# A change to a kernel

A Trainium2 kernel in Tile. Each change is traced through the code before it is run; then its result is given, and at the end why.

## The inputs

The reference program's inputs, by name, type and shape:

~~~text
x: float32 [2, 256, 256]
ctx_1024: float32 [2, 4096, 256]
mask_1x1xSxS2_if1: int32 [1, 1, 256, 4096]
mask_SxS2_ff0: float32 [256, 4096]
L0_xattn_Wq: float32 [256, 256]
L0_xattn_bq: float32 [256]
L0_xattn_Wk: float32 [256, 256]
L0_xattn_bk: float32 [256]
L0_xattn_Wv: float32 [256, 256]
L0_xattn_bv: float32 [256]
L0_xattn_Wo: float32 [256, 256]
L0_xattn_bo: float32 [256]
L0_attn_norm_w: float32 [256]
L0_attn_in_w: float32 [1024, 256]
L0_attn_in_b: float32 [1024]
L0_attn_dwa_k: float32 [512, 1, 4]
L0_attn_dwa_b: float32 [512]
L0_attn_A: float32 [512, 16]
L0_attn_Bm: float32 [16, 512]
L0_attn_sym_k: float32 [512, 1, 9]
L0_attn_sym_b: float32 [512]
L0_attn_pw_w: float32 [512, 512]
L0_attn_pw_b: float32 [512]
L0_attn_ha_w: float32 [256, 512]
L0_attn_ha_b: float32 [256]
L0_attn_hb_w: float32 [256, 512]
L0_attn_hb_b: float32 [256]
L0_attn_fuse_w: float32 [512, 512]
L0_attn_fuse_b: float32 [512]
L0_attn_out_w: float32 [256, 512]
L0_attn_out_b: float32 [256]
L0_ffn_ln1_g: float32 [256]
L0_ffn_ln1_b: float32 [256]
L0_ffn_w1: float32 [1024, 256]
L0_ffn_b1: float32 [1024]
L0_ffn_ln2_g: float32 [1024]
L0_ffn_ln2_b: float32 [1024]
L0_ffn_w2: float32 [256, 1024]
L0_ffn_b2: float32 [256]
L1_xattn_Wq: float32 [256, 256]
L1_xattn_bq: float32 [256]
L1_xattn_Wk: float32 [256, 256]
L1_xattn_bk: float32 [256]
L1_xattn_Wv: float32 [256, 256]
L1_xattn_bv: float32 [256]
L1_attn_Wq: float32 [256, 1024]
L1_attn_Wk: float32 [256, 1024]
L1_attn_Wv: float32 [256, 1024]
L1_attn_Wo: float32 [1024, 256]
L1_ffn_expert_embeddings: float32 [8, 256]
L1_ffn_first_linear: float32 [8, 512, 256]
L1_ffn_second_linear: float32 [8, 256, 512]
~~~

## The kernel

This version passes the check below. Parts that the changes do not touch are left out, as marked.

~~~python
from contextlib import ExitStack
import numpy as np
import concourse.bass as bass
import concourse.tile as tile
from concourse import mybir
from concourse.masks import make_identity
from concourse._compat import with_exitstack
F32 = mybir.dt.float32
BF16 = mybir.dt.bfloat16
I32 = mybir.dt.int32
AF = mybir.ActivationFunctionType
ALU = mybir.AluOpType
AX = mybir.AxisListType
P = 128
B = 2
S = 256
NTOK = B * S
NT = NTOK // P
D = 256
S2 = 4096
NKC = S2 // P
BIG = 3.0e38
ROUND = 12582912.0
C_ROT, C_TRI, C_CAUS = 0, 128, 256
C_COS, C_SIN, C_IOTA, C_LT, C_OWN = 384, 640, 896, 960, 1024
C_END = 1032
def interleave(*gens):
    live = list(gens)
    while live:
        for g in list(live):
            try:
                next(g)
            except StopIteration:
                live.remove(g)
class Kernel:
    def __init__(self, tc, T, out, ctx):
        self.tc, self.nc, self.T, self.out, self.ctx = tc, tc.nc, T, out, ctx
        nc = self.nc
        self.pers = ctx.enter_context(tc.tile_pool(name="pers", bufs=1))
        self.sm = ctx.enter_context(tc.tile_pool(name="sm", bufs=4))
        pers = self.pers
        self.x = pers.tile([P, NT, D], F32, name="x")
        self.xn = pers.tile([P, NT, D], F32, name="xn")
        self.xnT = pers.tile([P, 2, NTOK], F32, name="xnT")
        nc.sync.dma_start(self.x, T["x"].rearrange("b (t p) d -> p (b t) d", p=P))
        self.cst = pers.tile([P, C_END], F32, name="cst")
        nc.sync.dma_start(self.cst, T["cst"])
        self.ident = pers.tile([P, P], F32, name="ident")
        make_identity(nc, self.ident)
        self.identb = pers.tile([P, P], BF16, name="identb")
        nc.vector.tensor_copy(self.identb, self.ident)
        self.ones = pers.tile([P, P], F32, name="ones")
        nc.gpsimd.memset(self.ones, 1.0)
        self.nhalf = pers.tile([P, NT], F32, name="nhalf")
        nc.gpsimd.memset(self.nhalf, -0.5)
        self.flip = 0
    def open_psum(self, ones, twos, accs=0):
        es = ExitStack()
        self.ps1, self.ps2, self.ps3 = (
            es.enter_context(self.tc.tile_pool(name=f"{n}{ones}", bufs=k, space=bass.MemoryType.PSUM)) if k else None
            for n, k in (("ps1", ones), ("ps2", twos), ("ps3", accs))
        )
        return es
    def bank(self, name):
        return self.ps1.tile([P, 512], F32, name=name, tag="ps1")
    def bank2(self, name):
        return self.ps2.tile([P, 2, 512], F32, name=name, tag="ps2")
    def evac(self, out, in_):
        self.flip ^= 1
        if self.flip:
            self.nc.vector.tensor_copy(out, in_)
        else:
            self.nc.scalar.copy(out, in_)
    def bcast_load(self, dst, src):
        n = src.shape[0]
        self.nc.sync.dma_start(dst, src.rearrange("(o n) -> o n", o=1).to_broadcast([P, n]))
    def rstd(self, out, var, eps):
        nc = self.nc
        n = var.shape[1]
        ve = self.sm.tile([P, NT], F32, name="ve", tag="ve")
        nc.vector.tensor_scalar(ve[:, :n], var, eps, None, ALU.add)
        nc.gpsimd.tensor_tensor(out, ve[:, :n], self.nhalf[:, :n], ALU.pow)
    def layernorm(self, dst, src, eps=1e-5):
        nc = self.nc
        mv = self.sm.tile([P, NT, 2], F32, name="mv", tag="mv")
        for t in range(NT):
            st = self.sm.tile([P, 6], F32, name="bst", tag="bst")
            nc.vector.bn_stats(st, src[:, t, :])
            nc.vector.bn_aggr(mv[:, t, :], st)
        rs = self.sm.tile([P, NT], F32, name="rs", tag="rs")
# ... lines 91 to 95 left out
    def to_T(self, dst, src, scale=None):
        nc = self.nc
        for c in range(2):
            ps = self.bank("psT")
            for t in range(NT):
                nc.tensor.transpose(ps[:, t * P : (t + 1) * P], src[:, t, c * P : (c + 1) * P], self.ident)
            if scale is None:
                self.evac(dst[:, c, :], ps)
            else:
                nc.vector.tensor_scalar(dst[:, c, :], ps, scale[:, c : c + 1], None, ALU.mult)
    def project_T(self, w, m, rhs, nk, emit, width=NTOK):
        for i in range(m):
            ps = self.bank("psP")
            for k in range(nk):
                self.nc.tensor.matmul(ps[:, :width], lhsT=w(k, i), rhs=rhs[:, k, :], start=k == 0, stop=k == nk - 1)
            emit(i, ps[:, :width])
    def l0_xattn(self):
        nc, T, tc = self.nc, self.T, self.tc
        H, HD, VD, QK = 16, 16, 17, S2 // 4
        NP = H // 2
        es = ExitStack()
        a1 = es.enter_context(tc.tile_pool(name="a1", bufs=1))
        a2 = es.enter_context(tc.tile_pool(name="a2", bufs=2))
        wq = a1.tile([P, 2, NP, P], F32, name="wq4")
        nc.sync.dma_start(wq, T["x0_wq"])
        w = a1.tile([P, 2, 2, D], F32, name="wkv")
        nc.sync.dma_start(w, T["x0_wkv"])
        bias = a1.tile([P, 18], F32, name="bqk0")
        nc.sync.dma_start(bias, T["x0_b"])
        bq, bk, own = bias[:, 0:8], bias[:, 8:16], bias[:, 16:18]
        def load_ctx(b):
            src = T["ctxT"][b].rearrange("p a (r c) -> p a r c", r=4)
            tiles = {}
            for c in range(2):
                for k in range(2):
                    t = a1.tile([P, 4, 512], F32, name="ctx0", tag="ctx0", bufs=4)
                    nc.sync.dma_start(t, src[:, k, :, c * 512 : (c + 1) * 512])
                    tiles[k, c] = t
            return tiles
        ctx = {0: load_ctx(0)}
        madd = a1.tile([P, 2, S2], BF16, name="madd")
        any_ = a1.tile([P, 2], F32, name="any")
        for qc in range(2):
            for c in range(4):
                ks = slice(c * 1024, (c + 1) * 1024)
                mi = a2.tile([P, 1024], I32, name="mi", tag="p", bufs=6)
# ... lines 142 to 148 left out
        ps = self.bank("psA")[:, 0:S]
        for qc in range(2):
            nc.tensor.matmul(
                ps[:, qc * P : (qc + 1) * P], lhsT=any_[:, qc : qc + 1].to_broadcast([P, P]), rhs=self.ident,
                start=True, stop=True,
            )
        oab = a1.tile([P, 2, S], F32, name="oab")
        for i in range(2):
            nc.vector.tensor_scalar(oab[:, i], ps, own[:, i : i + 1], None, ALU.mult)
        some = a1.tile([P, S], F32, name="some")
        nc.vector.tensor_scalar(some, ps, 1.0, None, ALU.mult)
        none = a1.tile([P, S], F32, name="none")
        nc.vector.tensor_scalar(none, ps, 0.5, 3.0e38, ALU.is_lt, ALU.mult)
        bv = a1.tile([P, D], F32, name="bv")
        self.bcast_load(bv, T["x0_bv"])
        wo = a1.tile([P, 2, D], F32, name="wo")
        nc.sync.dma_start(wo, T["x0_wo"])
        bo = a1.tile([P, D], F32, name="bo")
        self.bcast_load(bo, T["x0_bo"])
        sel = a1.tile([P, VD], F32, name="sel")
        nc.sync.dma_start(sel, T["x0_sel"])
        oneb = a1.tile([P, P], BF16, name="oneb")
        nc.vector.memset(oneb, 1.0)
        split = [a1.tile([P, 4, 4, 32], BF16, name=f"split{i}") for i in range(2)]
        for t in split:
            nc.vector.memset(t, 0.0)
        addT = a1.tile([P, 8, 2, S], BF16, name="addT")
        keep = a1.tile([P, 8, 2, S], BF16, name="keep")
        def make_masks():
            for j in range(8):
                mi = a2.tile([P, 4, S], I32, name="mi", tag="p", bufs=6)
                nc.gpsimd.dma_start(mi, T["x0_maskT"][:, j])
                nc.vector.tensor_scalar(addT[:, j], mi[:, 0:2], 0, -BIG, ALU.is_equal, ALU.mult)
                nc.vector.tensor_tensor(addT[:, j], addT[:, j], some.unsqueeze(1).to_broadcast([P, 2, S]), ALU.mult)
                nc.vector.tensor_scalar(keep[:, j], mi[:, 2:4], 0, 3.0e38, ALU.not_equal, ALU.mult)
                nc.vector.tensor_tensor(keep[:, j], keep[:, j], none.unsqueeze(1).to_broadcast([P, 2, S]), ALU.max)
                yield
        def project_q(u, qz):
            b, hp = divmod(u, NP)
            ps = self.bank("psQ")[:, 0:S]
            for k in range(2):
                nc.tensor.matmul(
                    ps, lhsT=wq[:, k, hp, :], rhs=self.xnT[:, k, b * S : (b + 1) * S], start=k == 0, stop=k == 1
                )
            nc.vector.scalar_tensor_tensor(
                qz, ps.unsqueeze(1).to_broadcast([P, 2, S]), bq[:, hp : hp + 1], oab, ALU.add, ALU.mult
            )
        def project_k(u, kT, c):
            b, hp = divmod(u, NP)
            ps = self.bank("psK")
            for k in range(2):
                for r in range(4):
                    nc.tensor.matmul(
                        ps[32 * r : 32 * r + 32], lhsT=w[:, 0, k, 32 * hp : 32 * hp + 32], rhs=ctx[b][k, c][:, r],
                        start=k == 0, stop=k == 1, tile_position=(0, 32 * r),
                    )
            nc.scalar.activation(kT[:, c * 512 : (c + 1) * 512], ps, AF.Identity, bias=bk[:, hp : hp + 1])
        def project_v(b, j):
            n = 4 * H * VD
            vf = a1.tile([P, n + 16], F32, name="v", tag="v", bufs=9)
            v = vf[:, :n].rearrange("p (r h s) -> p r h s", r=4, h=H)
# ... lines 210 to 224 left out
        def take_max(u, mx, msh):
            nm = self.sm.tile([P, 4], F32, name="nm0", tag="nm0")
            nc.vector.tensor_reduce(nm, mx, AX.X, ALU.max, negate=True)
            sp = split[u % 2]
            for i in range(3):
                nc.vector.tensor_copy(sp[:, :, :, i], nm.unsqueeze(2).to_broadcast([P, 4, 4]))
                if i < 2:
                    rest = self.sm.tile([P, 4], F32, name="rest", tag="rest")
                    nc.vector.tensor_tensor(rest, nm, sp[:, :, 0, i], ALU.subtract)
                    nm = rest
            ps = self.bank("psM")
            for i in range(4):
                nc.tensor.matmul(
                    ps[:, i * P : (i + 1) * P], lhsT=sp[:, i].rearrange("p r c -> p (r c)"), rhs=self.identb,
                    start=True, stop=True,
                )
            nc.scalar.copy(msh, ps)
        def max_part(st, qz, kT, par, qc, c, a):
            cs = slice(c * 512, (c + 1) * 512)
            for i in range(2):
                rows = slice(64 * a + 32 * i, 64 * a + 32 * i + 32)
                nc.tensor.matmul(
                    st[:, i, :], lhsT=qz[rows, par, qc * P : (qc + 1) * P], rhs=kT[rows, cs],
                    start=True, stop=True, tile_position=(rows.start, 0),
                )
        def max_out(st, mx, par, qc, c, a):
            junk = a2.tile([P, 2, 512], BF16, name="junk", tag="junk", bufs=1)
            add = madd[:, qc, a * 2048 : (a + 1) * 2048].rearrange("p (r k) -> p r k", r=2)
            nc.vector.tensor_tensor_reduce(
                out=junk, in0=st, in1=add[:, :, c * 512 : (c + 1) * 512], scale=1.0, scalar=-3.4e38,
                op0=ALU.add, op1=ALU.max, accum_out=mx[:, 2 * par + qc, 2 * c + a : 2 * c + a + 1],
            )
        def weights_part(st, qz, kT, msh, r, j, p):
            rows = slice(32 * r, 32 * r + 32)
            nc.tensor.matmul(
                st, lhsT=oneb[32 * r : 32 * r + 3, :], rhs=msh[32 * r : 32 * r + 3, :], start=r > 1, stop=False,
                tile_position=(32 * r, 0),
            )
            nc.tensor.matmul(
                st, lhsT=kT[rows, j * P : (j + 1) * P], rhs=qz[rows].rearrange("p h q -> p (h q)"),
                start=False, stop=True, tile_position=(32 * r, 0),
            )
            nc.scalar.activation(p[:, :, r % 2, :], st.rearrange("p (h q) -> p h q", h=2), AF.Exp)
        def mask_part(p, j):
            pf = p.rearrange("p h r q -> p h (r q)")
            kf = keep[:, j].rearrange("p r q -> p (r q)")
            nc.vector.tensor_tensor(pf, pf, kf.unsqueeze(1).to_broadcast([P, 2, 2 * S]), ALU.min)
        def weigh(av, vf, ps, hp, j):
            for par in range(2):
                for r in range(4):
                    o = (r * H + 2 * hp + par) * VD
                    nc.tensor.matmul(
                        av[32 * r : 32 * r + 32, par, :], lhsT=vf[:, o : o + 32],
                        rhs=ps[r // 2][:, par, r % 2, :],
                        start=j == 0 and par == 0, stop=j == 7, tile_position=(0, 32 * r), skip_group_check=True,
                    )
        def collect(av, cxo, hp):
            avs = a2.tile([P, 2, S], F32, name="avs", tag="avs", bufs=1)
            nc.scalar.copy(avs, av)
            yield
            ps = self.bank("psC").rearrange("p (n s) -> p n s", n=4)
            for par in range(2):
                for qc in range(2):
                    nc.tensor.matmul(
                        ps[:, 2 * par + qc, 0:VD], lhsT=avs[:, par, qc * P : (qc + 1) * P], rhs=sel,
                        start=True, stop=True,
                    )
            rc = self.sm.tile([P, 4], F32, name="rc0", tag="rc0")
            nc.vector.reciprocal(rc, ps[:, :, HD])
            for par in range(2):
                nc.vector.tensor_tensor(
                    cxo[:, :, 2 * hp + par, :], ps[:, 2 * par : 2 * par + 2, 0:HD],
                    rc[:, 2 * par : 2 * par + 2].unsqueeze(2).to_broadcast([P, 2, HD]), ALU.mult,
                )
        def project_out(b, cxo):
            for qc in range(2):
                t = 2 * b + qc
                cf = cxo[:, qc].rearrange("p h s -> p (h s)")
                nc.vector.tensor_tensor(cf, cf, bv, ALU.add)
                ps = self.bank("psX")[:, 0:D]
                for k in range(2):
                    nc.tensor.transpose(ps[:, k * P : (k + 1) * P], cf[:, k * P : (k + 1) * P], self.ident)
                cT = a2.tile([P, 2, P], F32, name="cT", tag="cT")
                nc.scalar.copy(cT.rearrange("p a b -> p (a b)"), ps)
                ps = self.bank("psO")[:, 0:D]
                for k in range(2):
                    nc.tensor.matmul(ps, lhsT=cT[:, k, :], rhs=wo[:, k, :], start=k == 0, stop=k == 1)
                nc.vector.tensor_tensor(self.x[:, t, :], self.x[:, t, :], bo, ALU.add)
                nc.vector.tensor_tensor(self.x[:, t, :], self.x[:, t, :], ps, ALU.add)
                yield
        NU = B * NP
        kT, qz, mx, msh, av, vf, cxo, pt = {}, {}, {}, {}, {}, {}, {}, {}
        def prepare(u):
            kT[u] = a1.tile([P, QK], F32, name="kT", tag="kT", bufs=4)
            qz[u] = a1.tile([P, 2, S], F32, name="qz", tag="qz", bufs=4)
            project_q(u, qz[u])
            yield
            for c in range(2):
                project_k(u, kT[u], c)
                yield
        interleave(prepare(0))
        slow = [make_masks()]
        for g in range(8 * NU + 11):
# ... lines 328 to 335 left out
            if 1 <= w8 <= 8:
                vf[1, w8 - 1] = project_v(1, w8 - 1)
            for s in list(slow):
                if next(s, slow) is slow:
                    slow.remove(s)
            s1 = None
            if u < NU:
                par, qc, c = i // 4, (i // 2) % 2, i % 2
                if i == 0:
                    mx[u] = self.sm.tile([P, 4, 4], F32, name="mx0", tag="mx0")
                s1 = (par, qc, c)
            u2, j = divmod(g - 9, 8)
            s2 = 0 <= u2 < NU
            if i == 0 and 0 <= u - 1 < NU:
                msh[u - 1] = a2.tile([P, 2 * S], BF16, name="msh", tag="msh")
                take_max(u - 1, mx[u - 1], msh[u - 1])
            p2 = [a2.tile([P, 2, 2, S], F32, name="p", tag="p", bufs=6) for _ in range(2)] if s2 else None
            sT = {}
            if s2:
                for r in range(2):
                    sT[r] = self.bank("sT")
                    nc.tensor.matmul(
                        sT[r], lhsT=self.identb, rhs=addT[:, j, r].unsqueeze(1).to_broadcast([P, 2, S]),
                        start=True, stop=False,
                    )
            for a in (1, 0):
                if s1:
                    st = self.bank2("st")
                    max_part(st, qz[u], kT[u], *s1, a)
                if s2:
                    for r in range(2 * (1 - a), 2 * (1 - a) + 2):
                        weights_part(sT.get(r) if r < 2 else self.bank("sT"), qz[u2], kT[u2], msh[u2], r, j, p2[1 - a])
                if s1:
                    max_out(st, mx[u], *s1, a)
            if s2:
                mask_part(p2[1], j)
                pt[u2, j] = p2
            u3, j3 = divmod(g - 10, 8)
            if 0 <= u3 < NU:
                b3, hp3 = divmod(u3, NP)
                if j3 == 0:
                    av[u3] = self.ps3.tile([P, 2, S], F32, name="av", tag="av")
                    if hp3 == 0:
                        cxo[b3] = a2.tile([P, 2, H, HD], F32, name="cxo", tag="cxo")
                weigh(av[u3], vf[b3, j3], pt.pop((u3, j3)), hp3, j3)
                if j3 == 7:
                    slow.append(collect(av[u3], cxo[b3], hp3))
                    if hp3 == NP - 1:
                        interleave(*slow)
                        slow = [project_out(b3, cxo[b3])]
        interleave(*slow)
        es.close()
    def open_ring(self):
        self.ring = self.ctx.enter_context(self.tc.tile_pool(name="ring", bufs=24, side="right"))
    def slot(self, name, shape):
        n = int(np.prod(shape))
        assert n <= 1024
        t = self.ring.tile([P, 1024], F32, name=name, tag="w")[:, :n]
        if len(shape) == 2:
            t = t.rearrange("p (a b) -> p a b", a=shape[0])
        elif len(shape) == 3:
            t = t.rearrange("p (a b c) -> p a b c", a=shape[0], b=shape[1])
        return t
    def load(self, src):
        t = self.slot("w", src.shape[1:])
        self.nc.sync.dma_start(t, src)
        return t
    def load_rows(self, src):
        t = self.slot("w", src.shape)
        self.bcast_load(t, src)
        return t
    def l0_attn(self):
        nc, T, tc = self.nc, self.T, self.tc
        es = ExitStack()
        b1 = es.enter_context(tc.tile_pool(name="b1", bufs=1))
        w_in = [self.load(T["a0_in"][:, k]) for k in range(2)]
        cw = b1.tile([P, 88], F32, name="cw")
# ... lines 413 to 418 left out
        aw = b1.tile([P, 4, 16], F32, name="aw")
        nc.sync.dma_start(aw, T["a0_A"])
        bm = b1.tile([16, 512], F32, name="bm")
# ... lines 422 to 426 left out
        out_b = b1.tile([P, D], F32, name="out_b")
        self.bcast_load(out_b, T["a0_out_b"])
        self.layernorm(self.xn, self.x)
        h = b1.tile([P, NT, D], F32, name="h")
        mv = self.sm.tile([P, NT, 2], F32, name="mv", tag="mv")
        ms = self.sm.tile([P, NT], F32, name="ms", tag="ms")
        for t in range(NT):
            st = self.sm.tile([P, 6], F32, name="bst", tag="bst")
# ... lines 435 to 438 left out
        rs = self.sm.tile([P, NT], F32, name="rs", tag="rs")
# ... lines 440 to 442 left out
        hT = b1.tile([P, 2, NTOK], F32, name="hT")
        self.to_T(hT, h, scale=nw)
        PAD = 4
        val = b1.tile([P, 4, B, S + 2 * PAD], F32, name="val")
        nc.gpsimd.memset(val[:, :, :, 0:PAD], 0.0)
        nc.gpsimd.memset(val[:, :, :, PAD + S :], 0.0)
        gate = b1.tile([P, 4, NTOK], F32, name="gate")
        def in_out(i, ps):
            if i < 4:
                nc.scalar.activation(
                    val[:, i, :, PAD : PAD + S], ps.rearrange("p (b s) -> p b s", b=B), AF.Identity,
                    bias=in_b[:, 4 + i : 5 + i],
                )
            else:
                nc.scalar.activation(gate[:, i - 4, :], ps, AF.Sigmoid, bias=in_b[:, i - 4 : i - 3])
        self.project_T(lambda k, i: w_in[k][:, ((i + 4) % 8) * P : ((i + 4) % 8 + 1) * P], 8, hT, 2, in_out)
        def conv(name, taps, n, bias, off):
            y = b1.tile([P, 4, B, S], F32, name=name)
            for c in range(4):
                nc.vector.tensor_scalar(
                    y[:, c], val[:, c, :, off : off + S], taps[:, c, 0:1], bias[:, c : c + 1], ALU.mult, ALU.add
                )
                for k in range(1, n):
                    nc.vector.scalar_tensor_tensor(
                        y[:, c], val[:, c, :, off + k : off + k + S], taps[:, c, k : k + 1], y[:, c],
                        ALU.mult, ALU.add,
                    )
            return y.rearrange("p c b s -> p c (b s)")
        ya = conv("ya", dwa, 4, dwa_b, PAD - 1)
        yb = conv("yb", sym, 9, sym_b, 0)
        ps = self.bank("psA")
        for k in range(4):
            nc.tensor.matmul(ps[:16, :], lhsT=aw[:, k, :], rhs=ya[:, k, :], start=k == 0, stop=k == 3)
        a16 = b1.tile([16, 1, NTOK], F32, name="a16")
        nc.scalar.copy(a16[:, 0, :], ps[:16, :])
        a2 = b1.tile([P, 4, NTOK], F32, name="a2t")
        self.project_T(lambda k, i: bm[:, i * P : (i + 1) * P], 4, a16, 1, lambda i, ps: self.evac(a2[:, i, :], ps))
        cat = b1.tile([P, 4, NTOK], F32, name="cat")
        def ha_out(i, ps):
            nc.scalar.activation(cat[:, i, :], ps, AF.Identity, bias=ha_b[:, i : i + 1])
        self.project_T(lambda k, i: w_ha[:, k, i * P : (i + 1) * P], 2, a2, 4, ha_out)
        sg = b1.tile([P, 4, NTOK], F32, name="sg")
# ... lines 485 to 487 left out
        pw = b1.tile([P, 4, NTOK], F32, name="pw")
        def pw_out(i, ps):
            nc.scalar.activation(pw[:, i, :], ps, AF.Identity, bias=pw_b[:, i : i + 1])
        self.project_T(lambda k, i: w_pw[k // 2][:, k % 2, i * P : (i + 1) * P], 4, sg, 4, pw_out)
        def hb_out(i, ps):
            nc.scalar.activation(cat[:, 2 + i, :], ps, AF.Identity, bias=hb_b[:, i : i + 1])
        self.project_T(lambda k, i: w_hb[:, k, i * P : (i + 1) * P], 2, pw, 4, hb_out)
        y = b1.tile([P, 4, NTOK], F32, name="y")
        def fuse_out(i, ps):
            nc.vector.scalar_tensor_tensor(y[:, i, :], ps, fuse_b[:, i : i + 1], gate[:, i, :], ALU.add, ALU.mult)
        self.project_T(lambda k, i: w_fu[k // 2][:, k % 2, i * P : (i + 1) * P], 4, cat, 4, fuse_out)
        for t in range(NT):
# ... lines 500 to 504 left out
            tmp = self.sm.tile([P, D], F32, name="tmp", tag="tmp", bufs=2)
# ... lines 506 to 509 left out
    def quantize_weight(self, pool, w, n, name):
        nc = self.nc
        tot = self.sm.tile([P, len(w)], F32, name="tot", tag="tot")
# ... lines 513 to 516 left out
        ps = self.bank("psW")
# ... lines 518 to 521 left out
        mean = pool.tile([P, 1], F32, name=f"mean_{name}")
        nc.vector.tensor_scalar(mean, ps[:, 0:1], 1.0 / n, 1e-5, ALU.mult, ALU.max)
        sc = self.sm.tile([P, 1], F32, name="wsc", tag="wsc")
        nc.vector.reciprocal(sc, mean)
        outs = []
        for i, t in enumerate(w):
            q = pool.tile([P] + list(t.shape[1:]), BF16, name=f"q_{name}_{i}")
# ... lines 529 to 533 left out
    def quantize_act(self, q, h, mean, fac):
        nc = self.nc
        am = self.sm.tile([P, 1], F32, name="am", tag="am")
        nc.vector.tensor_reduce(am, h, AX.X, ALU.max, apply_absolute_value=True)
        nc.vector.tensor_scalar(am, am, 1e-5, None, ALU.max)
        sc = self.sm.tile([P, 1], F32, name="asc", tag="asc")
        nc.vector.reciprocal(sc, am)
        nc.vector.tensor_scalar(sc, sc, 127.0, None, ALU.mult)
        nc.vector.tensor_scalar(fac, am, mean, 1.0 / 127.0, ALU.mult, ALU.mult)
        nc.vector.tensor_scalar(h, h, sc, 127.0, ALU.mult, ALU.min)
        nc.vector.tensor_scalar(h, h, -128.0, ROUND, ALU.max, ALU.add)
        nc.vector.tensor_scalar(q, h, -ROUND, None, ALU.add)
    def l0_ffn(self):
        nc, T, tc = self.nc, self.T, self.tc
        H = 1024
        es = ExitStack()
        f1 = es.enter_context(tc.tile_pool(name="f1", bufs=1))
        f2 = es.enter_context(tc.tile_pool(name="f2", bufs=2))
        w1 = [self.load(T["f0_w1"][:, k]) for k in range(2)]
        w2 = [self.load(T["f0_w2"][:, 4 * k : 4 * k + 4]) for k in range(2)]
        g1 = f1.tile([P, D], F32, name="g1")
        self.bcast_load(g1, T["f0_g1"])
        be1 = f1.tile([P, D], F32, name="be1")
        self.bcast_load(be1, T["f0_be1"])
        b2 = f1.tile([P, D], F32, name="b2")
# ... lines 559 to 562 left out
        hn = f1.tile([P, NT, D], F32, name="hn")
        self.layernorm(hn, self.xn)
        def first(t):
# ... lines 566 to 568 left out
            qa = f2.tile([P, D], BF16, name="qa", tag="qa")
            fac = self.sm.tile([P, 1], F32, name="fac", tag="fac")
            self.quantize_act(qa, h, m1, fac)
            psT = self.ps1.tile([P, 2, P], BF16, name="psTb", tag="ps1")
            for k in range(2):
                nc.tensor.transpose(psT[:, k, :], qa[:, k * P : (k + 1) * P], self.identb)
            qT = f2.tile([P, 2, P], BF16, name="qTb", tag="qTb")
# ... lines 576 to 582 left out
            h2 = f2.tile([P, H], F32, name="h2", tag="h2", bufs=4)
# ... lines 584 to 586 left out
        def second(t, h2):
            st = self.sm.tile([P, 2, 6], F32, name="bst2", tag="bst2")
            for n in range(2):
                nc.vector.bn_stats(st[:, n, :], h2[:, n * 512 : (n + 1) * 512])
            mv = self.sm.tile([P, 2], F32, name="mv2", tag="mv2")
            nc.vector.bn_aggr(mv, st)
            rs = self.sm.tile([P, 1], F32, name="rs2", tag="rs2")
# ... lines 594 to 597 left out
            qb = f2.tile([P, H], BF16, name="qb", tag="qb")
            fac2 = self.sm.tile([P, 1], F32, name="fac2", tag="fac2")
            self.quantize_act(qb, h2, m2, fac2)
            psT = self.ps1.tile([P, 8, P], BF16, name="psTb2", tag="ps1")
            for k in range(8):
                nc.tensor.transpose(psT[:, k, :], qb[:, k * P : (k + 1) * P], self.identb)
            qT2 = f2.tile([P, 8, P], BF16, name="qTb2", tag="qTb2")
# ... lines 605 to 608 left out
            tmp = self.sm.tile([P, D], F32, name="tmp", tag="tmp", bufs=2)
# ... lines 610 to 616 left out
    def l1_xattn(self):
        nc, T, tc = self.nc, self.T, self.tc
        es = ExitStack()
        c1 = es.enter_context(tc.tile_pool(name="c1", bufs=1))
        c2 = es.enter_context(tc.tile_pool(name="c2", bufs=2))
        wqk = self.load(T["x1_wqk"])
        wv = c1.tile([P, 2, D], F32, name="wv1")
        nc.sync.dma_start(wv, T["x1_wv"])
        bqk = c1.tile([P, 4], F32, name="bqk")
        nc.sync.dma_start(bqk, T["x1_bqk"])
        bv = c1.tile([P, D], F32, name="bv1")
# ... lines 628 to 630 left out
        wqT = c1.tile([P, 2, NTOK], F32, name="wqT")
        def q_out(i, ps):
            nc.vector.tensor_scalar(wqT[:, i, :], ps, bqk[:, i : i + 1], 1.0 / 16.0, ALU.add, ALU.mult)
        self.project_T(lambda k, i: wqk[:, k, i * P : (i + 1) * P], 2, self.xnT, 2, q_out)
        qk = c1.tile([P, 2, NTOK], F32, name="qk")
# ... lines 636 to 638 left out
        sb = c1.tile([P, NT], F32, name="sb")
        ps = self.bank("psB")
# ... lines 641 to 647 left out
        def get_mask(qc):
            return [
                self.load(T["x1_mask"][qc * P : (qc + 1) * P, i * 1024 : (i + 1) * 1024]) for i in range(4)
            ]
        def scores(t, ctxT, mask, res):
            sc = c2.tile([P, S2], F32, name="sc", tag="sc")
# ... lines 654 to 664 left out
            nm = self.sm.tile([P, 1], F32, name="nm1", tag="nm1")
            nc.vector.tensor_reduce(nm, sc, AX.X, ALU.max, negate=True)
            su = self.sm.tile([P, 1], F32, name="su1", tag="su1")
            nc.scalar.activation(sc, sc, AF.Exp, bias=nm, accum_out=su)
            rc = self.sm.tile([P, 1], F32, name="rc1", tag="rc1")
            nc.vector.reciprocal(rc, su)
            res.append((sc, rc))
        def weigh(t, sc, rc, cn):
            av = self.bank("av1")[:, :D]
            def add(i, pT):
                for c in range(4):
                    nc.tensor.matmul(
                        av, lhsT=pT[:, c, :], rhs=cn[i][:, c, :], start=i + c == 0, stop=i == 7 and c == 3
                    )
            before = None
            for i in range(8):
                ps = self.bank2("psT1")[:, 0, :]
                for c in range(4):
                    nc.tensor.transpose(
                        ps[:, c * P : (c + 1) * P], sc[:, (4 * i + c) * P : (4 * i + c + 1) * P], self.ident
                    )
                pT = c2.tile([P, 4, P], F32, name="pT", tag="pT", bufs=3)
                self.evac(pT.rearrange("p a b -> p (a b)"), ps)
                if before is not None:
                    add(*before)
                before = (i, pT)
                yield
            add(*before)
            u = c2.tile([P, D], F32, name="u", tag="u")
            nc.vector.tensor_scalar(u, av, rc, None, ALU.mult)
            ps = self.bank2("psU")[:, 0, 0:D]
            for k in range(2):
                nc.tensor.transpose(ps[:, k * P : (k + 1) * P], u[:, k * P : (k + 1) * P], self.ident)
            uT = c2.tile([P, 2, P], F32, name="uT", tag="uT")
            nc.vector.tensor_copy(uT.rearrange("p a b -> p (a b)"), ps)
            ps = self.bank2("psO1")[:, 0, 0:D]
            for k in range(2):
                nc.tensor.matmul(ps, lhsT=uT[:, k, :], rhs=wv[:, k, :], start=k == 0, stop=k == 1)
            nc.vector.tensor_tensor(self.x[:, t, :], self.x[:, t, :], bv, ALU.add)
            nc.vector.tensor_tensor(self.x[:, t, :], self.x[:, t, :], ps, ALU.add)
# ... lines 705 to 718 left out
    def l1_attn(self):
        nc, T, tc = self.nc, self.T, self.tc
        es = ExitStack()
        d1 = es.enter_context(tc.tile_pool(name="d1", bufs=1))
        rp = ExitStack()
        d0 = rp.enter_context(tc.tile_pool(name="d0", bufs=2))
# ... lines 725 to 730 left out
        for n in "qk":
            r = d1.tile([P, 8, NTOK], F32, name=n + "T")
            rT[n] = r
            def rope(i, ps, n=n, r=r):
                raw = d0.tile([P, B, S], F32, name="raw", tag="raw")
# ... lines 736 to 741 left out
                sn = d0.tile([P, B, S], F32, name="sn", tag="sn")
# ... lines 743 to 752 left out
        d2 = es.enter_context(tc.tile_pool(name="d2", bufs=2))
        v = d1.tile([P, NT, 1024], F32, name="v1")
# ... lines 755 to 763 left out
        oT = d1.tile([P, 8, NTOK], F32, name="oT")
        qT, kT = rT["q"], rT["k"]
        def softmax(b, hg):
            causal = hg < 2
            probs = []
            for qc in range(2):
# ... lines 770 to 785 left out
                nm = self.sm.tile([P, 4], F32, name="nm4", tag="nm4")
                nc.vector.tensor_reduce(nm, st[:, :, :nk], AX.X, ALU.max, negate=True)
                su = self.sm.tile([P, 4], F32, name="su4", tag="su4")
                p = d2.tile([P, 4, S], F32, name="p4", tag="p4", bufs=4)
# ... lines 790 to 793 left out
                rc = self.sm.tile([P, 4], F32, name="rc4", tag="rc4")
# ... lines 795 to 800 left out
        def weigh(b, hg, probs):
            causal = hg < 2
            blocks = [(0, 0), (0, 1), (1, 1)] if causal else [(0, 0), (0, 1), (1, 0), (1, 1)]
            nb = len(blocks) * P
            ot = self.bank("ot").rearrange("p (h s) -> p h s", h=2)
            for par in range(2):
                psT = self.bank2("psT2")
                for hh in range(2):
                    for n, (kc, qc) in enumerate(blocks):
                        nc.tensor.transpose(
                            psT[:, hh, n * P : (n + 1) * P],
                            probs[qc][:, 2 * par + hh, kc * P : (kc + 1) * P], self.ident,
                        )
                pT = d2.tile([P, 2, 512], F32, name="pT2", tag="pT2", bufs=2)
                self.evac(pT[:, :, :nb], psT[:, :, :nb])
                for hh in range(2):
                    h = 4 * hg + 2 * hh + par
                    for kc in range(2):
                        q0 = P if causal and kc == 1 else 0
                        nc.tensor.matmul(
                            ot[64 * par : 64 * par + 64, hh, q0:],
                            lhsT=v[:, 2 * b + kc, 64 * h : 64 * h + 64],
                            rhs=pT[:, hh, kc * S : kc * S + S - q0],
                            start=kc == 0, stop=kc == 1,
                        )
            self.evac(oT[:, 2 * hg : 2 * hg + 2, b * S : (b + 1) * S], ot)
        groups = [(b, hg) for b in range(B) for hg in range(4)]
        before = None
# ... lines 829 to 841 left out
    def l1_ffn(self):
        nc, T, tc = self.nc, self.T, self.tc
        E, CAP = 8, 64
        cst = self.cst
        es = ExitStack()
        e1 = es.enter_context(tc.tile_pool(name="e1", bufs=1))
        e2 = es.enter_context(tc.tile_pool(name="e2", bufs=2))
        emb = e1.tile([P, 2, E], F32, name="emb")
# ... lines 850 to 854 left out
        ps = self.bank("psD").rearrange("p (t e) -> p t e", e=E)
# ... lines 856 to 860 left out
        dot = e1.tile([P, NT, E], F32, name="dot")
        nc.vector.tensor_copy(dot, ps[:, 0:NT, :])
        rank = e1.tile([P, NT, E], F32, name="rank")
        before = cst[:, C_LT : C_LT + E * E].rearrange("p (a b) -> p a b", a=E)
        for t in range(NT):
            row = dot[:, t, :].unsqueeze(1).to_broadcast([P, E, E])
            col = dot[:, t, :].unsqueeze(2).to_broadcast([P, E, E])
            gt = e2.tile([P, E, E], F32, name="gt", tag="gt")
            eq = e2.tile([P, E, E], F32, name="eq", tag="eq")
# ... lines 870 to 874 left out
        sel = e1.tile([P, NT, E], F32, name="selx")
        nc.vector.tensor_scalar(sel, rank, 1.5, None, ALU.is_lt)
        mx = e1.tile([P, NT], F32, name="mxd")
        nc.vector.tensor_reduce(mx, dot, AX.X, ALU.max)
        wt = e1.tile([P, NT, E], F32, name="wt")
# ... lines 880 to 882 left out
        su = e1.tile([P, NT], F32, name="sud")
# ... lines 884 to 886 left out
        one = e1.tile([P, NT, E], F32, name="one")
        nc.vector.tensor_scalar(one, wt, 0.0, None, ALU.is_gt)
        ps = self.bank("psC").rearrange("p (t e) -> p t e", e=E)
# ... lines 890 to 895 left out
        place = e1.tile([P, NT, E], F32, name="place")
        nc.vector.tensor_tensor(place, ps[:, 0:NT, :], one, ALU.mult)
        nc.vector.tensor_scalar(place, place, -1.0, None, ALU.add)
        pick = e1.tile([P, NT, E, CAP], F32, name="pick")
        wpT = e1.tile([P, E // 2, NTOK], F32, name="wpT")
        wps = []
        for t in range(NT):
# ... lines 903 to 906 left out
            wp = e1.tile([P, E, CAP], F32, name=f"wp{t}")
# ... lines 908 to 911 left out
        gT = e1.tile([P, 2, E * CAP], F32, name="gT")
# ... lines 913 to 928 left out
        ex = e1.tile([P, E // 2, D], F32, name="ex")
        for pr in range(E // 2):
            po = self.bank("psE")[:, 0:D]
            for i in range(2):
# ... lines 933 to 940 left out
                it = e2.tile([P, 4, CAP], F32, name="it", tag="it")
# ... lines 942 to 958 left out
def tile_perceiver(ctx: ExitStack, tc: tile.TileContext, T, out):
    k = Kernel(tc, T, out, ctx)
    with k.open_psum(3, 2, 1):
        k.l0_xattn()
    ctx.enter_context(k.open_psum(2, 3))
    k.open_ring()
    k.l0_attn()
    k.l0_ffn()
    k.l1_xattn()
    k.l1_attn()
    k.l1_ffn()
def constants():
# ... lines 971 to 981 left out
    c[:, C_COS : C_COS + S] = np.cos(ang)
    c[:, C_SIN : C_SIN + S] = np.sin(ang)
    c[:, C_IOTA : C_IOTA + 64] = np.arange(64)
    e = np.arange(8)
    c[:, C_OWN : C_OWN + 8] = p[:, None] // 16 == e[None, :]
    c[:, C_LT : C_LT + 64] = (e[None, :] < e[:, None]).reshape(-1)
    return c
def chunks(a):
    return a.reshape(-1, P, *a.shape[1:]).swapaxes(0, 1)
def layout(i):
    t = {"x": i["x"], "cst": constants()}
    ctx = i["ctx_1024"]
    t["ctxT"] = ctx.transpose(0, 2, 1).reshape(B, 2, P, S2).swapaxes(1, 2)
    t["ctx"] = ctx.reshape(B, NKC, P, D).swapaxes(1, 2)
    m = i["mask_1x1xSxS2_if1"].reshape(S, S2)
    t["x0_mask"] = m
    t["x0_maskT"] = m.T.reshape(4, 8, P, S).transpose(2, 1, 0, 3)
    wq = chunks(i["L0_xattn_Wq"].T).reshape(P, 2, 8, 1, 32)
    t["x0_wq"] = np.broadcast_to(wq, (P, 2, 8, 4, 32)).reshape(P, 2, 8, P)
    t["x0_wkv"] = np.stack([chunks(i[f"L0_xattn_W{n}"].T) for n in "kv"], axis=1)
    p = np.arange(P)
    own = np.where((p[:, None] % 32) // 16 == np.arange(2)[None, :], np.float32(0.25), np.float32(0.0))
    b4 = {n: np.tile(i[f"L0_xattn_b{n}"].reshape(8, 32).T, (4, 1)) for n in "qk"}
    t["x0_b"] = np.concatenate([b4["q"], b4["k"], own], axis=1)
    t["x0_sel"] = (p[:, None] % 32 == np.arange(17)[None, :]).astype(np.float32)
    t["x0_wo"] = chunks(i["L0_xattn_Wo"].T)
    t["x0_bv"], t["x0_bo"] = i["L0_xattn_bv"], i["L0_xattn_bo"]
    a = {k[8:]: v for k, v in i.items() if k.startswith("L0_attn_")}
    t["a0_in"] = chunks(a["in_w"].T)
    t["a0_A"], t["a0_Bm"] = chunks(a["A"]), a["Bm"]
    for n in ("pw", "ha", "hb", "fuse", "out"):
        t[f"a0_{n}"] = chunks(a[n + "_w"].T)
    t["a0_out_b"] = a["out_b"]
    cols = [chunks(a[n]) for n in ("norm_w", "in_b", "dwa_b", "sym_b", "pw_b", "fuse_b", "ha_b", "hb_b")]
    cols += [chunks(a["dwa_k"][:, 0]).reshape(P, 16), chunks(a["sym_k"][:, 0]).reshape(P, 36)]
    small = np.zeros((P, 88), np.float32)
    cols = np.concatenate(cols, axis=1)
    small[:, : cols.shape[1]] = cols
    t["a0_small"] = small
    f = {k[7:]: v for k, v in i.items() if k.startswith("L0_ffn_")}
    t["f0_w1"], t["f0_w2"] = chunks(f["w1"].T), chunks(f["w2"].T)
    t["f0_g1"], t["f0_be1"], t["f0_g2"], t["f0_be2"] = f["ln1_g"], f["ln1_b"], f["ln2_g"], f["ln2_b"]
    t["f0_b1"], t["f0_b2"] = f["b1"], f["b2"]
# ... lines 1025 to 1036 left out
def kernel(**inputs):
# ... lines 1038 to 1040 left out
    arrays, T = {}, {}
    for name, a in layout({k: np.asarray(v) for k, v in inputs.items()}).items():
        arrays[f"in_{name}"] = a
        T[name] = nc.dram_tensor(f"in_{name}", a.shape, mybir.dt.from_np(a.dtype), kind="ExternalInput").ap()
    out = nc.dram_tensor("out_0", (B, S, D), F32, kind="ExternalOutput").ap()
# ... lines 1046 to 1050 left out
~~~

## The check

Each version is built for the chip and then run in the instruction-level simulator with its race detector on. The run must end, and the outputs must be finite and agree with the reference within bounds. A version can fail by a data race, a semaphore race, a deadlock, NaN or inf, wrong values, a read of memory that it has not written, or a refusal by the build. The simulator fills memory that was never written with NaN and refuses most reads of bytes that still belong to an earlier tile. Tile gives a tile its slot at its first write; tiles of one tag take their slots in the order in which the code first writes them, while other ready work may be reordered; a deadlock over slots is found when the kernel is built. The race detector takes semaphore waits and drains, with what follows from them, as order. Queue order serves between TensorE's matmuls and transposes, except in the row-tile case below; on another engine it does not order a compute instruction's write after an earlier compute instruction's read, whatever the distance. It also counts as data races, when nothing orders them, two engines on one PSUM bank and 32-partition quadrant, reads included; two matmuls from different row tiles of one tiling mode into one bank and quadrant; and two Pool instructions in which different Q7 cores both read or both write the same 16 partitions, the cores being counted from each operand's start partition. A wait on an engine's compute instruction covers its earlier compute instructions. Most reads of SBUF or PSUM bytes last written under another tensor's name are refused, padding included.

## Change 1, to the kernel above

~~~diff
--- before.py
+++ after.py
@@ -178,9 +178,9 @@
             for j in range(8):
                 mi = a2.tile([P, 4, S], I32, name="mi", tag="p", bufs=6)
                 nc.gpsimd.dma_start(mi, T["x0_maskT"][:, j])
-                nc.vector.tensor_scalar(addT[:, j], mi[:, 0:2], 0, -BIG, ALU.is_equal, ALU.mult)
+                nc.vector.tensor_scalar(addT[:, j], mi[:, 0::2], 0, -BIG, ALU.is_equal, ALU.mult)
                 nc.vector.tensor_tensor(addT[:, j], addT[:, j], some.unsqueeze(1).to_broadcast([P, 2, S]), ALU.mult)
-                nc.vector.tensor_scalar(keep[:, j], mi[:, 2:4], 0, 3.0e38, ALU.not_equal, ALU.mult)
+                nc.vector.tensor_scalar(keep[:, j], mi[:, 1::2], 0, 3.0e38, ALU.not_equal, ALU.mult)
                 nc.vector.tensor_tensor(keep[:, j], keep[:, j], none.unsqueeze(1).to_broadcast([P, 2, S]), ALU.max)
                 yield
         def project_q(u, qz):
@@ -254,10 +254,17 @@
                 out=junk, in0=st, in1=add[:, :, c * 512 : (c + 1) * 512], scale=1.0, scalar=-3.4e38,
                 op0=ALU.add, op1=ALU.max, accum_out=mx[:, 2 * par + qc, 2 * c + a : 2 * c + a + 1],
             )
-        def weights_part(st, qz, kT, msh, r, j, p):
+        def weights_part(qz, kT, msh, r, j, p):
             rows = slice(32 * r, 32 * r + 32)
+            st = self.bank("sT")
+            if r % 2 == 0:
+                nc.tensor.matmul(
+                    st, lhsT=self.identb, rhs=addT[:, j, r // 2].unsqueeze(1).to_broadcast([P, 2, S]),
+                    start=True, stop=False,
+                )
+            yield
             nc.tensor.matmul(
-                st, lhsT=oneb[32 * r : 32 * r + 3, :], rhs=msh[32 * r : 32 * r + 3, :], start=r > 1, stop=False,
+                st, lhsT=oneb[32 * r : 32 * r + 3, :], rhs=msh[32 * r : 32 * r + 3, :], start=r % 2 == 1, stop=False,
                 tile_position=(32 * r, 0),
             )
             nc.tensor.matmul(
@@ -265,28 +272,29 @@
                 start=False, stop=True, tile_position=(32 * r, 0),
             )
             nc.scalar.activation(p[:, :, r % 2, :], st.rearrange("p (h q) -> p h q", h=2), AF.Exp)
-        def mask_part(p, j):
-            pf = p.rearrange("p h r q -> p h (r q)")
-            kf = keep[:, j].rearrange("p r q -> p (r q)")
-            nc.vector.tensor_tensor(pf, pf, kf.unsqueeze(1).to_broadcast([P, 2, 2 * S]), ALU.min)
-        def weigh(av, vf, ps, hp, j):
-            for par in range(2):
-                for r in range(4):
-                    o = (r * H + 2 * hp + par) * VD
+        def mask_part(p, a, j):
+            nc.vector.tensor_tensor(
+                p[:, :, 1, :], p[:, :, 1, :], keep[:, j, a].unsqueeze(1).to_broadcast([P, 2, S]), ALU.min
+            )
+        def weigh(av, vf, p, hp, a, j):
+            for r in range(2):
+                for par in range(2):
+                    o = ((2 * a + r) * H + 2 * hp + par) * VD
+                    c = 64 * par + 32 * r
                     nc.tensor.matmul(
-                        av[32 * r : 32 * r + 32, par, :], lhsT=vf[:, o : o + 32],
-                        rhs=ps[r // 2][:, par, r % 2, :],
-                        start=j == 0 and par == 0, stop=j == 7, tile_position=(0, 32 * r), skip_group_check=True,
+                        av[c : c + 32, :], lhsT=vf[:, o : o + 32], rhs=p[:, par, r, :],
+                        start=j == 0 and a == 0, stop=j == 7 and a == 1, tile_position=(0, c), skip_group_check=True,
                     )
         def collect(av, cxo, hp):
-            avs = a2.tile([P, 2, S], F32, name="avs", tag="avs", bufs=1)
+            avs = a2.tile([P, S], F32, name="avs", tag="avs")
             nc.scalar.copy(avs, av)
             yield
             ps = self.bank("psC").rearrange("p (n s) -> p n s", n=4)
             for par in range(2):
+                rows = slice(64 * par, 64 * par + 64)
                 for qc in range(2):
                     nc.tensor.matmul(
-                        ps[:, 2 * par + qc, 0:VD], lhsT=avs[:, par, qc * P : (qc + 1) * P], rhs=sel,
+                        ps[:, 2 * par + qc, 0:VD], lhsT=avs[rows, qc * P : (qc + 1) * P], rhs=sel[rows],
                         start=True, stop=True,
                     )
             rc = self.sm.tile([P, 4], F32, name="rc0", tag="rc0")
@@ -349,40 +357,34 @@
             if i == 0 and 0 <= u - 1 < NU:
                 msh[u - 1] = a2.tile([P, 2 * S], BF16, name="msh", tag="msh")
                 take_max(u - 1, mx[u - 1], msh[u - 1])
-            p2 = [a2.tile([P, 2, 2, S], F32, name="p", tag="p", bufs=6) for _ in range(2)] if s2 else None
-            sT = {}
-            if s2:
-                for r in range(2):
-                    sT[r] = self.bank("sT")
-                    nc.tensor.matmul(
-                        sT[r], lhsT=self.identb, rhs=addT[:, j, r].unsqueeze(1).to_broadcast([P, 2, S]),
-                        start=True, stop=False,
-                    )
-            for a in (1, 0):
+            for a in range(2):
+                scores = []
+                if s2:
+                    p = pt[u2, j, a] = a2.tile([P, 2, 2, S], F32, name="p", tag="p", bufs=6)
+                    scores = [weights_part(qz[u2], kT[u2], msh[u2], 2 * a + r, j, p) for r in range(2)]
+                    for part in scores:
+                        next(part)
                 if s1:
                     st = self.bank2("st")
-                    max_part(st, qz[u], kT[u], *s1, a)
+                    max_part(st, qz[u], kT[u], *s1, 1 - a)
+                interleave(*scores)
+                if s1:
+                    max_out(st, mx[u], *s1, 1 - a)
                 if s2:
-                    for r in range(2 * (1 - a), 2 * (1 - a) + 2):
-                        weights_part(sT.get(r) if r < 2 else self.bank("sT"), qz[u2], kT[u2], msh[u2], r, j, p2[1 - a])
-                if s1:
-                    max_out(st, mx[u], *s1, a)
-            if s2:
-                mask_part(p2[1], j)
-                pt[u2, j] = p2
-            u3, j3 = divmod(g - 10, 8)
-            if 0 <= u3 < NU:
-                b3, hp3 = divmod(u3, NP)
-                if j3 == 0:
-                    av[u3] = self.ps3.tile([P, 2, S], F32, name="av", tag="av")
-                    if hp3 == 0:
-                        cxo[b3] = a2.tile([P, 2, H, HD], F32, name="cxo", tag="cxo")
-                weigh(av[u3], vf[b3, j3], pt.pop((u3, j3)), hp3, j3)
-                if j3 == 7:
-                    slow.append(collect(av[u3], cxo[b3], hp3))
-                    if hp3 == NP - 1:
-                        interleave(*slow)
-                        slow = [project_out(b3, cxo[b3])]
+                    mask_part(p, a, j)
+                u3, j3 = divmod(g - 10, 8)
+                if 0 <= u3 < NU:
+                    b3, hp3 = divmod(u3, NP)
+                    if j3 == 0 and a == 0:
+                        av[u3] = self.ps3.tile([P, S], F32, name="av", tag="av")
+                        if hp3 == 0:
+                            cxo[b3] = a2.tile([P, 2, H, HD], F32, name="cxo", tag="cxo")
+                    weigh(av[u3], vf[b3, j3], pt.pop((u3, j3, a)), hp3, a, j3)
+                    if j3 == 7 and a == 1:
+                        slow.append(collect(av[u3], cxo[b3], hp3))
+                        if hp3 == NP - 1:
+                            interleave(*slow)
+                            slow = [project_out(b3, cxo[b3])]
         interleave(*slow)
         es.close()
     def open_ring(self):
~~~

### Trace

1. Hunks in order.
 - `make_masks`: `addT[:, j]` now from `mi[:, 0::2]`, `keep[:, j]` from `mi[:, 1::2]` (tag "p").
 - `weights_part`: becomes a generator, takes its own `bank("sT")` (tag ps1, 3 bufs), does the identity matmul for even r, yields, then the two row-tile matmuls and the Exp.
 - `mask_part`: one half tile, `p[:, :, 1, :]` against `keep[:, j, a]`.
 - `weigh`: per half a, output `av[c : c + 32, :]`, c = 64·par + 32·r.
 - `collect`: `avs` is [P, S] with 2 bufs; its matmuls contract over 64 rows, `avs[rows, ...]` with `sel[rows]`, into `psC`.
 - Main loop: a runs 0, 1; `pt` keyed (u, j, a); `av` is [P, S] in ps3; `weigh` runs per half; collect queued at j3 == 7 and a == 1.

2. Masks. `mi` dim 1 has 4 entries, so `0::2` gives r = 0, 2 and `1::2` gives r = 1, 3; both are [P, 2, S], matching `addT[:, j]` and `keep[:, j]`. The reader of addT uses `r // 2` for r = 0, 2, giving entries 0 and 1. The reader of keep uses `a` with half index 1, that is r = 2a + 1 = 1, 3, giving entries 0 and 1. Indices agree.

3. `weights_part` flags. For r = 0 and 2 the bank is started by the identity matmul (`start=True`), then the `oneb` matmul has `start=r % 2 == 1` false, so it accumulates. For r = 1 and 3 the `oneb` matmul starts; its output covers all 128 partitions and 512 columns. The last matmul has `stop=True`. Do two row tiles of one mode share a bank here? Within one bank both tiled matmuls use position (32r, 0), the same row tile; the identity matmul is full 128 rows, another mode. The two r values of a half take different banks. Closed.

4. Slots for sT. First writes at a half: r even (identity), then `st` in ps2, then r odd after the yield. `interleave(*scores)` resumes the first part, which ends, then the second. Each bank is released by its Exp, which depends on matmuls already emitted and, for even r, on a slot of tag "p". Three ps1 slots hold two live sT tiles; the odd tile, though requested early, gets its slot at its first write, after the even one. No cycle appears. Banks: 3 + 2·2 + 1 = 8; `av` at 1 KiB pads to one bank.

5. Tag "p", 6 slots of 4 KiB. At trip g, a = 0: live are (g−1, 0), (g−1, 1) and the new (g, 0). `weigh` pops (g−1, 0), then a = 1 adds (g, 1). At most three tiles plus the transient `mi`. First trip with s2 is g = 9; u3 starts at g = 10, j3 = 0, popping (0, 0, 0), stored at g = 9. Last trip g = 8·16 + 10 = 138: g − 10 = 128, so u3 = 16 and no `weigh` runs; g = 137 has u3 = 15, j3 = 7, stored at g = 136. Every byte of p is written by the Exp for r % 2 = 0 and 1 before its read.

6. `weigh`. a = 0: c = 0, 64 (r = 0), 32, 96 (r = 1); all four quadrants started at j = 0. a = 1 adds source r = 2, 3 onto the same quadrants with start false. Does a start clear another group? The Trainium skill's page "PSUM — Partial Sum Buffer" gives the cleared region as bank × written quadrants, and each group has its own quadrant. All four contract over 128 rows at row position 0 and differ in column tile, which may share a bank. Last lhsT offset: (3·16 + 15)·17 = 1071, end 1103, within n + 16 = 1104. Quadrants 64·par and 64·par + 32 together hold all four r for par. Values are right.

7. `av` reuse, one slot. Collect for u3 is appended at j3 = 7, a = 1, and its copy is emitted at the start of the next trip, before the next `weigh`; at the end of a batch `interleave(*slow)` emits it. `avs` uses 2 × 1 KiB, the same as 1 × 2 KiB earlier. Closed.

8. `collect` matmuls. For par = 0: `avs[0:64, ...]` and `sel[0:64]`, K = 64, so the row tile starts at 0. For par = 1: rows 64 to 127, so the row tile starts at 64; the page "TensorE: Matmul & The Clock Gate" says the row position must match where `lhsT` and `rhs` start. Output `ps[:, 2 * par + qc, 0:VD]` has 128 partitions, thus all four quadrants. Arithmetic: `sel` has p % 32 == n, so rows 64·par to 64·par + 63 sum the two quadrants of that par. Values are right on paper.

9. Where do these outputs lie? `ps = self.bank("psC").rearrange("p (n s) -> p n s", n=4)` is one tile of 512 fp32, exactly one 2 KiB bank. n = 0, 1 come from row tile 0 and n = 2, 3 from row tile 64, at column offsets 0, 128, 256, 384, 17 columns each. Emission order is (par 0, qc 0), (0, 1), (1, 0), (1, 1). Is anything ordering the second against the third? Both read `avs` and `sel`, both long written, and write disjoint columns; no result of one feeds the other and there is no consumer between. The `reciprocal` follows all four. Tile leaves two TensorE instructions with queue order only. The skill's PSUM page says different row tiles may not access one bank at the same time, that software must synchronise them, and that such pairs of one tiling mode raise the collision error at 4 or more fp32 columns; 17 exceeds that. The check counts this pair as a data race. Disjoint columns give no relief, since the rule is bank × quadrant.

10. Contrast inside the code: `max_part` also uses two row tiles (rows 64a + 32i), but writes `st[:, i, :]`, i selecting separate banks of `bank2`. The removed form of collect contracted all 128 rows with `sel`, so it had a single full row tile. The new form has lost that property.

11. First occurrence: u3 = 0 ends at g = 17, its copy is emitted at g = 18, and the psC matmuls at g = 19 when the generator resumes. It repeats for all 16 units. The left-out lines (328 to 335, `project_v`) do not touch psC ordering.

12. Weighing: masks, PSUM flags, slots and sums all hold. The one fault is in `collect`: back-to-back K = 64 matmuls from row tiles 0 and 64 into the same bank and quadrants with no wait between, present on every schedule. The forecast is a reported data race, with values otherwise expected correct.

Verdict before the run: it fails with a data race (chance of passing: 6 in 100).

### Result

The version failed with a data race.

~~~text
PsumBankConflict: PSUM bank conflict (core 0): PE WRITE(psC_992) and the earlier PE WRITE(psC_992) both use PSUM bank 1, partitions 0-31, and nothing orders them: the earlier instruction is PE instruction #472 and engine PE is only synchronized with PE instructions through #452. PSUM collision: two Tensor Engine matmuls from different row tiles (stationary operands at SBUF partitions 0 and 64, tiling mode 64x128) write the same PSUM bank quadrant (partitions 0-127 and 0-127) without ordering. The PE array runs different row tiles of one tiling mode concurrently; on trn2 this is NRT error 1004 (PSUM_COLLISION) at 4 or more fp32 columns per matmul and silently wrong sums at 1-2 columns.
Prior Instruction I-994 :  PE Matmult out=[dt.float32@psC_992_set+128:[[512, 128], [1, 17]]] in=[dt.float32@sel_188_set:[[17, 64], [1, 17]], dt.float32@avs_949_set+128:[[256, 64], [1, 128]]] start_tensor_calc=True stop_tensor_calc=True tile_size=(64, 128) tile_position=(0, 0) 
Current Instruction I-995 :  PE Matmult out=[dt.float32@psC_992_set+256:[[512, 128], [1, 17]]] in=[dt.float32@sel_188_set+1088:[[17, 64], [1, 17]], dt.float32@avs_949_set+16384:[[256, 64], [1, 128]]] start_tensor_calc=True stop_tensor_calc=True tile_size=(64, 128) tile_position=(64, 0) 
~~~

## Trying a fix

Step 9 found it. I-994 (`par` 0, `qc` 1, byte 128·4 of `psC_992` in columns: +128) and I-995 (`par` 1, `qc` 0, +256) use row tiles 0 and 64 in bank 1. Each row tile needs its own bank.

~~~diff
--- before.py
+++ after.py
@@ -290,5 +290,5 @@
             nc.scalar.copy(avs, av)
             yield
-            ps = self.bank("psC").rearrange("p (n s) -> p n s", n=4)
+            ps = self.bank2("psC").rearrange("p a (n s) -> p (a n) s", n=2)
             for par in range(2):
                 rows = slice(64 * par, 64 * par + 64)
~~~

The view has four blocks of 256 columns, so indices 0 and 1 (row tile 0) lie in the first bank and 2 and 3 (row tile 64) in the second; all readers keep their indices. PSUM stays at 8 banks. The new risk is `psC` taking turns with `st` in the two ps2 slots, but it needs only `avs` from an earlier trip and is freed by vector reads, so no cycle is expected. A second, hidden fault remains possible. Chance of passing: 90 in 100.

The patched version passed the check.

The pass confirms that separate banks for the two row tiles remove the race, with slots and sums sound; it was not run on a chip. This cures the fault and keeps the 64-row split, but `psC` now takes a two-bank slot shared with `st`. An order between the two `par` pairs would also serve, so "Each row tile needs its own bank" is too strict. "byte 128·4 of `psC_992` in columns: +128" means column 128, byte 512. "only `avs` from an earlier trip" fails at `hp3 == NP - 1`: `interleave(*slow)` emits copy and matmuls in one trip.

## Why change 1 failed

The deciding rule stands in the check and in the Trainium skill's page "PSUM — Partial Sum Buffer": matmuls from different row tiles of one tiling mode may not use one bank and quadrant unordered, and disjoint columns do not help. Before the change, full-height `avs` and `sel` operands gave `collect` a single row tile. A chip would be harmed too: the page gives error 1004 from 4 columns up, and 17 is above that.

The trace in hindsight. The forecast before the first run was right. Steps 8 and 9 decided it: step 8 gives the two row tiles, step 9 the shared bank and the missing order. Step 9 goes too far only in calling `avs` "long written": for the last unit of a batch its copy is emitted just before these matmuls. That orders nothing between the two `par` pairs.

Rechecked: 1071 + 32 = 1103 within 1104, three live `p` tiles in 6 slots, last trip 138, and 3 + 4 + 1 = 8 banks.

The patched version changes one line, the allocation of `psC`, and leaves the masks, score banks, `p` slots and `weigh` as change 1 wrote them. Its pass settles the doubts about the score banks, `p` slots and `weigh` in the simulator, and with them the trace's view that this arithmetic is right. Step 11 names left-out lines but does not rest on them.

To carry over. When a change slices a matmul's contraction partitions into separate calls, list each call's row tile, output bank and quadrants. Two different row tiles of one mode in one bank and quadrant need an order between them, even with disjoint columns.
